# Expert routing rebuilt on the top-8 and match-replace instructions, and the tail of the expert pass reordered on TensorE

A Trainium2 kernel in raw Bass, reviewed for correctness before it was run.

## The reference

~~~python
import numpy as np
import jax
import jax.numpy as jnp
def _softmax(x, axis=-1):
    return jax.nn.softmax(x, axis=axis)
def _gelu(x):
    return jax.nn.gelu(x, approximate=True)
def _silu(x):
    return jax.nn.silu(x)
def _sigmoid(x):
    return jax.nn.sigmoid(x)
def _layernorm(x, axis=-1, eps=1e-05):
    m = jnp.mean(x, axis=axis, keepdims=True)
    v = jnp.var(x, axis=axis, keepdims=True)
    return (x - m) / jnp.sqrt(v + eps)
def _scatter_add(tgt, idx, src, axis=0):
    return tgt.at[idx].add(src)
def _segment_sum(src, seg, n):
    return jax.ops.segment_sum(src, seg, n)
kernel_name = 'mk_flamingo_gated_d1_seqx_r8_ab9dc0'
def setup_inputs(seed: int=0):
    np.random.seed(seed)
    _w = jnp.asarray
    def _rec_inputs():
        import jax
        import jax.numpy as jnp
        _rk = jax.random.key(seed)
        x = 7.22e-05 + 1 * jax.random.normal(jax.random.fold_in(_rk, 1), (64, 64, 128), jnp.float32)
        _lenS = 64 - jax.random.randint(jax.random.fold_in(_rk, 7), (64,), 0, max(1, 64 // 4) + 1, jnp.int32)
        _lenS2 = 64 - jax.random.randint(jax.random.fold_in(_rk, 8), (64,), 0, max(1, 64 // 4) + 1, jnp.int32)
        _ctx_1024P = jax.random.normal(jax.random.fold_in(_rk, 11), (64, 16, 128), jnp.float32)
        _ctx_1024c = jax.random.dirichlet(jax.random.fold_in(_rk, 511), 0.3 * jnp.ones((16,), jnp.float32), (64, 64))
        _ctx_1024t = jnp.einsum('bsk,bkd->bsd', _ctx_1024c, _ctx_1024P)
        _ctx_1024t = _ctx_1024t * jax.lax.rsqrt(jnp.mean(jnp.square(_ctx_1024t)) + 1e-12) * 0.953939
        ctx_1024 = 4.13588e-05 + 0.999923 * (_ctx_1024t + 0.3 * jax.random.normal(jax.random.fold_in(_rk, 611), (64, 64, 128), jnp.float32))
        _g = jax.random.normal(jax.random.fold_in(_rk, 9001), (2, 1), jnp.float32)
        _g = jnp.sign(_g) * jnp.maximum(jnp.abs(_g), 1.0) + (_g == 0) * 1.0
        g_xattn = _g[0]
        g_ffn = _g[1]
        return (x, ctx_1024, g_xattn, g_ffn)
    x, ctx_1024, g_xattn, g_ffn = _rec_inputs()
    def _L0_xattn_setup():
        import jax, jax.numpy as jnp
        import numpy as np
        N_HEADS = 16
        key = jax.random.key(seed)
        ks = jax.random.split(key, 12)
        B, L, D = (4, 256, 128)
        s = 1.0 / np.sqrt(D)
        return {'queries': jax.random.normal(ks[0], (B, L, D), dtype=jnp.float32), 'keys': jax.random.normal(ks[1], (B, L, D), dtype=jnp.float32), 'values': jax.random.normal(ks[2], (B, L, D), dtype=jnp.float32), 'Wq': jax.random.normal(ks[3], (D, D), dtype=jnp.float32) * s, 'bq': jnp.zeros((D,), dtype=jnp.float32), 'Wk': jax.random.normal(ks[4], (D, D), dtype=jnp.float32) * s, 'bk': jnp.zeros((D,), dtype=jnp.float32), 'Wv': jax.random.normal(ks[5], (D, D), dtype=jnp.float32) * s, 'bv': jnp.zeros((D,), dtype=jnp.float32), 'Wo': jax.random.normal(ks[6], (D, D), dtype=jnp.float32) * s, 'bo': jnp.zeros((D,), dtype=jnp.float32)}
    _L0_xattn_all = _L0_xattn_setup()
    _L0_xattn_in = {k: v for k, v in _L0_xattn_all.items() if k in ('Wq', 'bq', 'Wk', 'bk', 'Wv', 'bv', 'Wo', 'bo')}
    del _L0_xattn_all
    def _L0_ffn_setup():
        import jax, jax.numpy as jnp
        import numpy as np
        H, I, E_ROUTED, TOP_K = (128, 352, 7, 2)
        B, S = (4, 256)
        def _expert(h, g, u, d):
            return jnp.einsum('...i,hi->...h', jax.nn.silu(h @ g.T) * (h @ u.T), d)
        key = jax.random.key(seed)
        ks = jax.random.split(key, 10)
        sc = 0.02
        return {'x': jax.random.normal(ks[0], (B, S, H), dtype=jnp.float32), 'sg': jax.random.normal(ks[1], (I, H), dtype=jnp.float32) * sc, 'su': jax.random.normal(ks[2], (I, H), dtype=jnp.float32) * sc, 'sd': jax.random.normal(ks[3], (H, I), dtype=jnp.float32) * sc, 'rg': jax.random.normal(ks[4], (E_ROUTED, I, H), dtype=jnp.float32) * sc, 'ru': jax.random.normal(ks[5], (E_ROUTED, I, H), dtype=jnp.float32) * sc, 'rd': jax.random.normal(ks[6], (E_ROUTED, H, I), dtype=jnp.float32) * sc, 'wr': jax.random.normal(ks[7], (E_ROUTED, H), dtype=jnp.float32) * sc, 'rb': jnp.zeros((E_ROUTED,), dtype=jnp.float32)}
    _L0_ffn_all = _L0_ffn_setup()
    _L0_ffn_in = {k: v for k, v in _L0_ffn_all.items() if k in ('sg', 'su', 'sd', 'rg', 'ru', 'rd', 'wr', 'rb')}
    del _L0_ffn_all
    return {'x': x, 'ctx_1024': ctx_1024, 'g_xattn': g_xattn, 'g_ffn': g_ffn, 'L0_xattn_Wq': _L0_xattn_in['Wq'], 'L0_xattn_bq': _L0_xattn_in['bq'], 'L0_xattn_Wk': _L0_xattn_in['Wk'], 'L0_xattn_bk': _L0_xattn_in['bk'], 'L0_xattn_Wv': _L0_xattn_in['Wv'], 'L0_xattn_bv': _L0_xattn_in['bv'], 'L0_xattn_Wo': _L0_xattn_in['Wo'], 'L0_xattn_bo': _L0_xattn_in['bo'], 'L0_ffn_sg': _L0_ffn_in['sg'], 'L0_ffn_su': _L0_ffn_in['su'], 'L0_ffn_sd': _L0_ffn_in['sd'], 'L0_ffn_rg': _L0_ffn_in['rg'], 'L0_ffn_ru': _L0_ffn_in['ru'], 'L0_ffn_rd': _L0_ffn_in['rd'], 'L0_ffn_wr': _L0_ffn_in['wr'], 'L0_ffn_rb': _L0_ffn_in['rb']}
def reference(x, ctx_1024, g_xattn, g_ffn, L0_xattn_Wq, L0_xattn_bq, L0_xattn_Wk, L0_xattn_bk, L0_xattn_Wv, L0_xattn_bv, L0_xattn_Wo, L0_xattn_bo, L0_ffn_sg, L0_ffn_su, L0_ffn_sd, L0_ffn_rg, L0_ffn_ru, L0_ffn_rd, L0_ffn_wr, L0_ffn_rb):
    import jax
    import jax.numpy as jnp
    def _L0_xattn_ref(queries, keys, values, Wq, bq, Wk, bk, Wv, bv, Wo, bo):
        import jax, jax.numpy as jnp
        import numpy as np
        N_HEADS = 16
        B, L, D = queries.shape
        H = N_HEADS
        dk = D // H
        def split_heads(x):
            return x.reshape(B, L, H, dk).transpose(0, 2, 1, 3)
        q = split_heads(queries @ Wq + bq)
        k = split_heads(keys @ Wk + bk)
        v = split_heads(values @ Wv + bv)
        U = max(1, L // 2)
        q_norm = jnp.linalg.norm(q, axis=-1)
        _, idx = jax.lax.top_k(q_norm, U)
        idx_e = idx[..., None]
        q_s = jnp.take_along_axis(q, idx_e, axis=2)
        k_s = jnp.take_along_axis(k, idx_e, axis=2)
        v_s = jnp.take_along_axis(v, idx_e, axis=2)
        scores = jnp.einsum('bhud,bhwd->bhuw', q_s, k_s) / jnp.sqrt(jnp.float32(dk))
        attn = jax.nn.softmax(scores, axis=-1)
        context = jnp.einsum('bhuw,bhwd->bhud', attn, v_s)
        b_ix = jnp.arange(B)[:, None, None]
        h_ix = jnp.arange(H)[None, :, None]
        full = jnp.zeros((B, H, L, dk), dtype=context.dtype)
        full = full.at[b_ix, h_ix, idx, :].set(context)
        out = full.transpose(0, 2, 1, 3).reshape(B, L, D)
        return out @ Wo + bo
    def _L0_ffn_ref(x, sg, su, sd, rg, ru, rd, wr, rb):
        import jax, jax.numpy as jnp
        import numpy as np
        H, I, E_ROUTED, TOP_K = (128, 352, 7, 2)
        B, S = (4, 256)
        def _expert(h, g, u, d):
            return jnp.einsum('...i,hi->...h', jax.nn.silu(h @ g.T) * (h @ u.T), d)
        shared_out = _expert(x, sg, su, sd)
        logits = x @ wr.T + rb
        probs = jax.nn.softmax(logits, axis=-1)
        scores, idx = jax.lax.top_k(probs, TOP_K)
        scores = scores / scores.sum(axis=-1, keepdims=True)
        w = jnp.sum(scores[..., None] * jax.nn.one_hot(idx, E_ROUTED, dtype=x.dtype), axis=-2)
        out = shared_out
        for e in range(E_ROUTED):
            out = out + w[..., e:e + 1] * _expert(x, rg[e], ru[e], rd[e])
        return out
    x = x + jnp.tanh(g_xattn[0]) * _L0_xattn_ref(_layernorm(x, axis=-1), ctx_1024, ctx_1024, L0_xattn_Wq, L0_xattn_bq, L0_xattn_Wk, L0_xattn_bk, L0_xattn_Wv, L0_xattn_bv, L0_xattn_Wo, L0_xattn_bo)
    x = x + jnp.tanh(g_ffn[0]) * _L0_ffn_ref(_layernorm(x, axis=-1), L0_ffn_sg, L0_ffn_su, L0_ffn_sd, L0_ffn_rg, L0_ffn_ru, L0_ffn_rd, L0_ffn_wr, L0_ffn_rb)
    return x
_drawn_inputs = setup_inputs
def setup_inputs(seed=0):
    import zlib
    import numpy as np
    out = dict(_drawn_inputs(seed))
    spreads = {'L0_xattn_bq': (0.0, 0.1),
     'L0_xattn_bk': (0.0, 0.8),
     'L0_xattn_bv': (0.0, 0.1),
     'L0_xattn_bo': (0.0, 0.1),
     'L0_ffn_rb': (0.0, 0.8)}
    factors = {'L0_ffn_sg': 6.365,
     'L0_ffn_su': 6.19,
     'L0_ffn_sd': 6.239,
     'L0_ffn_rg': 8.0,
     'L0_ffn_ru': 8.0,
     'L0_ffn_rd': 8.0,
     'L0_ffn_wr': 8.0}
    for name, (base, spread) in spreads.items():
        noise = np.random.default_rng([zlib.crc32(name.encode()), seed]).standard_normal(out[name].shape)
        drawn = base * np.exp(spread * noise) if base else spread * noise
        out[name] = jnp.asarray(drawn.astype(out[name].dtype))
    for name, factor in factors.items():
        out[name] = (out[name] * factor).astype(out[name].dtype)
    return out
~~~

## The kernel before

This version passed the check below.

Parts that the change does not touch are left out, as marked.

~~~python
from contextlib import ExitStack
import concourse.bass as bass
from concourse import mybir
F32 = mybir.dt.float32
F32R = mybir.dt.float32r
BF16 = mybir.dt.bfloat16
ALU = mybir.AluOpType
ACT = mybir.ActivationFunctionType
AX = mybir.AxisListType
P = 128
D = 128
B, L = 64, 64
H, DK = 16, 8
U = L // 2
I = 352
E = 8
GB = 8
NG = B // GB
GT = GB * L
NT = GT // P
CH = [(0, 128), (128, 128), (256, 96)]
NC_ = len(CH)
NS = E * NC_
HS = 8
VW = DK + 1
def stages(batch_at, context_at):
    scores = {batch_at(b): b for b in range(GB)}
    context = {context_at(m): m for m in range(NT)}
    return {"queries": {n - 3: b for n, b in scores.items()}, "scores": scores,
            "transposes": {n + 1: b for n, b in scores.items()}, "probs": {n + 2: b for n, b in scores.items()},
            "context": context, "normalise": {n + 1: m for n, m in context.items()},
            "project": {n + 2: m for n, m in context.items()}}
BESIDE = stages(lambda b: 8 + 3 * (b // 2) + b % 2, lambda m: 11 + 3 * m)
ALONE = stages(lambda b: 8 + b, lambda m: 11 + 2 * m)
DOWN_AT = {8: 0, 10: 1, 12: 2, 14: 3, **{3 * e + 4: e for e in range(4, E - 1)}}
SPREAD_AT = {n - 1: e for n, e in DOWN_AT.items()}
WEIGH_AT = {n + 1: e for n, e in DOWN_AT.items()}
WT_AT = 6
GUP = 4
SPLIT_AT = {8 + 2 * k: k for k in range(GUP + NC_)}
BIG = 1e30
EPS = 1e-5
SCALE = float(DK) ** -0.5
def gated_block(nc, x, ctxT, gates, wq, bq, wk, bk, wv, bv, wo, bo, wgu, wd, wrT, rb, out):
    st = ExitStack()
    with st:
        def sb(name, shape, dt=F32):
            return st.enter_context(nc.sbuf_tensor(name, shape, dt))
        def sem(name):
            return st.enter_context(nc.semaphore(name))
        bank = [st.enter_context(nc.psum_tensor(f"bank{i}", [P, 512], F32)) for i in range(8)]
        ident = sb("ident", [P, P])
        quadpick = sb("quadpick", [P, GB, 4, L], BF16)
        picked = sb("picked", [P, GB, 4])
        quadmask = sb("quadmask", [P, 4])
        headsum = sb("headsum", [P, GB, P])
        rowmask = sb("rowmask", [P, 4])
        halfmask = sb("halfmask", [P, 2])
        pick16 = sb("pick16", [16, E, P], F32R)
        firstof = sb("firstof", [P, E - 1])
        negh = sb("negh", [P, NT])
        wq_sb, wk_sb, wv_sb, wo_sb = (sb(n, [P, D]) for n in ("wq_sb", "wk_sb", "wv_sb", "wo_sb"))
        bqk = sb("bqk", [P, 2])
        bv_b = sb("bv_b", [P, D])
        bv_rest = sb("bv_rest", [P, D])
        bv_part = sb("bv_part", [P, 3, D], BF16)
        bv_parts = sb("bv_parts", [P, D], BF16)
        ones = sb("ones", [P, P], BF16)
        bo_b = sb("bo_b", [P, D])
        tbo = sb("tbo", [P, D])
        rb_b = sb("rb_b", [P, E - 1])
        gate_in = sb("gate_in", [P, 2])
        tgate = sb("tgate", [P, 2])
        wr_sb = sb("wr_sb", [P, 8])
        wr_hi = sb("wr_hi", [P, 8], F32R)
        wr_lo = sb("wr_lo", [P, 8], F32R)
        GUW = E * 2 * I
        gu_hi = sb("gu_hi", [P, GUW], F32R)
        gu_lo = sb("gu_lo", [P, GUW], F32R)
        wd_hi = sb("wd_hi", [P, NC_, E * D], F32R)
        wd_lo = sb("wd_lo", [P, NC_, E * D], F32R)
        xg = sb("xg", [P, NT, D])
        xpb = sb("xpb", [P, NT, D])
        x2 = sb("x2", [P, NT, D])
        ctx = sb("ctx", [P, GB, 2, L])
# ... lines 86 to 103 left out
        seld = sb("seld", [P, 2, L])
        selP = sb("selP", [P, NT, H])
        vblk = sb("vblk", [P, GB * 8, 2, VW])
        mx = sb("mx", [P, 2, 8])
        prob = sb("prob", [P, 2, 8, L])
        pick16f = prob[0:16].rearrange("p s a k -> p (s a k)").rearrange("p (e n) -> p e n", e=E)
        probT = sb("probT", [P, 2, 512])
        rec = sb("rec", [P, 2, H])
        recs = sb("recs", [P, 2, H])
        cn = sb("cn", [P, 2, D])
        cnT = sb("cnT", [P, 2, D])
        xn2 = xn
        xhi = sb("xhi", [P, GT], F32R)
        xlo = sb("xlo", [P, GT], F32R)
        lg = sb("lg", [P, NT, 7])
        lt = sb("lt", [P, NT, 7])
        oh1 = sb("oh1", [P, NT, 7])
        oh2 = sb("oh2", [P, NT, 7])
        rs = sb("rs", [P, 8, NT])
        W = sb("W", [P, NT, 8])
        W16 = sb("W16", [P, NT, 16])
        whi = sb("whi", [P, NT, 8], F32R)
        WT = sb("WT", [16, GT], F32R)
        work = sb("work", [P, 6144])
        wB = work[:, 0:1024].rearrange("p (s t) -> p s t", s=2)
        acc = work[:, 1024:1536]
        yw = work[:, 1536:2048]
        lgT = qexp[0:8, 0:2].rearrange("p b r l -> p (b r l)")
        fin = work[:, 2048:2560].rearrange("p (m d) -> p m d", m=NT)
        x2keep = work[:, 2560:3072].rearrange("p (m d) -> p m d", m=NT)
        tg = work[:, 3072:4096].rearrange("p (s t) -> p s t", s=2)
        ag = work[:, 4096:5120].rearrange("p (s t) -> p s t", s=2)
        hg = work[:, 5120:6144].rearrange("p (s t) -> p s t", s=2)
# ... lines 137 to 140 left out
        c_ident = sem("c_ident")
        c_gp = sem("c_gp")
        c_masks = sem("c_masks")
        c_zero = sem("c_zero")
# ... lines 145 to 196 left out
        bn2_ok = sem("bn2_ok")
        mv2_ok = sem("mv2_ok")
        var2_ok = sem("var2_ok")
        rstd2_ok = sem("rstd2_ok")
        xn2_ok = sem("xn2_ok")
        xn2T_ps = sem("xn2T_ps")
        xhi_ok = sem("xhi_ok")
        lg_ps = sem("lg_ps")
        last_ok = sem("last_ok")
        lgT_ps = sem("lgT_ps")
        lgT_ok = sem("lgT_ok")
        lg_ok = sem("lg_ok")
        rt_ok = sem("rt_ok")
        dif_ok = sem("dif_ok")
        edif_ok = sem("edif_ok")
        w_ok = sem("w_ok")
        var_w = sem("var_w")
        wT_ps = sem("wT_ps")
        wT_ok = sem("wT_ok")
        wB_ps = sem("wB_ps")
        wB_ok = sem("wB_ok")
        g_ps = sem("g_ps")
        u_ps = sem("u_ps")
        t_ok = sem("t_ok")
        a_ok = sem("a_ok")
        h_ok = sem("h_ok")
        hi_ok = sem("hi_ok")
        lo_ok = sem("lo_ok")
        y_ps = sem("y_ps")
# ... lines 226 to 246 left out
        def raw_weights(k):
# ... lines 248 to 251 left out
            return work[0:CH[c][1], c * w:c * w + E * D]
        def split_weights(k, gate_up, down):
            if k < GUP:
                return gate_up[:, k * GUW // GUP:(k + 1) * GUW // GUP]
            return down[0:CH[k - GUP][1], k - GUP]
        x_v = x.rearrange("(t p) d -> p t d", p=P)
        out_v = out.rearrange("(t p) d -> p t d", p=P)
        @block.sync
        def _(sp):
# ... lines 261 to 273 left out
            def store(g):
                sp.wait_ge(fin_ok, 1)
                sp.dma_start(out_v[:, bass.ds(g * NT, NT), :], fin).then_inc(out_done, 16)
            def landed():
                sp.wait_ge(x_in, 16)
                sp.wait_ge(ctx_in, 32)
            load_x(0)
            for dst, src in ((wq_sb, wq), (wk_sb, wk), (wv_sb, wv), (wo_sb, wo)):
                sp.dma_start(dst[:], src).then_inc(wqkv_in, 16)
            load_ctx(0)
            for dst, src in ((bqk[:, 0:1], bq.unsqueeze(1)), (bqk[:, 1:2], bk.unsqueeze(1)),
                             (wr_sb[:, 0:7], wrT),
                             (bv_b[:], bv.unsqueeze(0).broadcast_to([P, D])),
                             (bo_b[:], bo.unsqueeze(0).broadcast_to([P, D])),
                             (rb_b[:], rb.unsqueeze(0).broadcast_to([P, 7])),
                             (gate_in[:], gates.unsqueeze(0).broadcast_to([P, 2]))):
                sp.dma_start(dst, src).then_inc(small_in, 16)
            for k in range(GUP):
                sp.dma_start(raw_weights(k), wgu[:, k * GUW // GUP:(k + 1) * GUW // GUP]).then_inc(gu_in[k], 16)
            next_group(1)
            for c, (c0, w) in enumerate(CH):
                sp.wait_ge(wgt_lo, c + 1)
                sp.dma_start(raw_weights(GUP + c).rearrange("p (e h) -> p e h", e=E),
                             wd[:, c0:c0 + w, :].rearrange("e i h -> i e h")).then_inc(wd_in[c], 16)
            sp.wait_ge(x_in, 32)
            sp.wait_ge(ctx_in, 64)
            meet(sp)
            next_group(2)
            landed()
# ... lines 303 to 313 left out
            sp.wait_ge(fin_ok, 2)
            sp.dma_start(out_v[:, (NG - 1) * NT:NG * NT, :], fin).then_inc(out_done, 16)
            sp.wait_ge(out_done, 32)
        @block.gpsimd
        def _(gp):
            gp.memset(ident[:], 0.0).then_inc(c_gp, 1)
            gp.memset(negh[:], -0.5).then_inc(c_gp, 1)
            gp.memset(wr_sb[:, 7:8], 0.0).then_inc(c_gp, 1)
            gp.wait_ge(c_gp, 3)
            gp.affine_select(out=ident[:], in_=ident[:], compare_op=ALU.not_equal, fill=1.0, base=0,
                             pattern=[[-1, P]], channel_multiplier=1).then_inc(c_ident, 1)
            def masks():
                gp.memset(headsum[:], 1.0).then_inc(c_gp, 1)
                gp.memset(pick16f, 0.0).then_inc(c_gp, 1)
                for e in range(E - 1):
                    gp.memset(firstof[:, e:e + 1], float(7 - e)).then_inc(c_gp, 1)
                gp.wait_ge(c_gp, 12)
                gp.affine_select(out=headsum[:], in_=headsum[:], compare_op=ALU.is_ge, fill=0.0, base=0,
                                 pattern=[[P, GB], [-DK, P]], channel_multiplier=1).then_inc(c_gp, 1)
                gp.wait_ge(c_gp, 13)
                gp.affine_select(out=headsum[:], in_=headsum[:], compare_op=ALU.is_ge, fill=0.0, base=DK - 1,
                                 pattern=[[-P, GB], [DK, P]], channel_multiplier=-1).then_inc(c_masks, 1)
                gp.affine_select(out=pick16f, in_=pick16f, compare_op=ALU.not_equal, fill=1.0, base=0,
                                 pattern=[[-1, E], [0, P]], channel_multiplier=1).then_inc(c_gp, 1)
                gp.wait_ge(c_gp, 14)
                gp.affine_select(out=pick16f, in_=pick16f, compare_op=ALU.not_equal, fill=1.0, base=-E,
                                 pattern=[[-1, E], [0, P]], channel_multiplier=1).then_inc(c_pick, 1)
            def expand_queries(b):
                gp.tensor_tensor(
                    qexp[:, b], q[:, b * L:(b + 1) * L].unsqueeze(1).broadcast_to([P, 4, L]),
                    rowmask[:].unsqueeze(2).broadcast_to([P, 4, L]), ALU.mult).then_inc(qexp_ok, 1)
            def attend(n, at):
                if n == 0:
                    gp.wait_ge(var_ok, 1)
                    gp.tensor_tensor(rstd[:], ve[:], negh[:], ALU.pow).then_inc(rstd_ok, 1)
                if n == 1:
                    gp.wait_ge(tbo_ok, 1)
                    gp.tensor_tensor(xpb[:], xg[:], tbo[:].unsqueeze(1).broadcast_to([P, NT, D]),
                                     ALU.add).then_inc(xpb_ok, 1)
                if n == 2:
                    gp.wait_ge(q_ok, 1)
# ... lines 355 to 360 left out
            def weights_lo(k):
                gp.wait_ge(wgt_hi, k + 1)
                gp.tensor_tensor(split_weights(k, gu_lo, wd_lo), raw_weights(k),
                                 split_weights(k, gu_hi, wd_hi).bitcast(F32), ALU.subtract).then_inc(wgt_lo, 1)
            def lo_part(n):
                w = CH[n % 3][1]
                gp.wait_ge(hi_ok, n + 1)
                gp.tensor_tensor(h_lo[0:w, n % HS], hg[0:w, n % 2], h_hi[0:w, n % HS].bitcast(F32),
                                 ALU.subtract).then_inc(lo_ok, 1)
            def add_expert(e):
                gp.wait_ge(yw_ok, e + 1)
                if e == 0:
                    gp.tensor_copy(acc, yw).then_inc(acc_ok, 1)
                else:
                    gp.wait_ge(acc_ok, e)
                    gp.tensor_tensor(acc, acc, yw, ALU.add).then_inc(acc_ok, 1)
            def iteration(experts, attention, finishing=False):
                at = BESIDE if experts else ALONE
                for n in range(NS):
                    if finishing and n == 0:
                        gp.tensor_tensor(acc, acc, yw, ALU.add).then_inc(last_ok, 1)
                    if attention and n == 0:
                        attend(0, at)
                    if experts and n >= 1:
                        lo_part(n - 1)
                    if experts and n in WEIGH_AT:
                        add_expert(WEIGH_AT[n])
                    if attention and n > 0:
                        attend(n, at)
                    if not experts and n in SPLIT_AT:
                        weights_lo(SPLIT_AT[n])
                if experts:
                    lo_part(NS - 1)
            masks()
            iteration(False, True)
# ... lines 396 to 404 left out
        def _(act):
            act.wait_ge(small_in, 16 * 7)
            act.activation(tgate[:], gate_in[:], ACT.Tanh).then_inc(tgate_ok, 1)
            def weights_hi(k):
                act.wait_ge(gu_in[k] if k < GUP else wd_in[k - GUP], 16)
                act.copy(split_weights(k, gu_hi, wd_hi), raw_weights(k)).then_inc(wgt_hi, 1)
            def spread_values(hv):
# ... lines 412 to 459 left out
            def exponentials(b):
                act.wait_ge(sub_ok, b + 1)
                act.activation(prob[:, b % 2], prob[:, b % 2], ACT.Exp, scale=SCALE).then_inc(exp_ok, 1)
            def iteration(experts, attention, finishing=False):
                at = BESIDE if experts else ALONE
                for n in range(NS):
                    if experts and n == 3:
                        if finishing:
                            act.wait_ge(fin_ok, 1)
                        act.copy(x2keep, x2[:]).then_inc(keep_ok, 1)
                    if attention and n in at["probs"]:
                        probT_copy(at["probs"][n])
                    if attention and n in at["project"]:
                        ctx_copy(at["project"][n])
                    if experts:
                        if n in DOWN_AT:
                            weight_copy(DOWN_AT[n])
                        gate_tanh(n)
                    if attention and n in at["transposes"]:
                        exponentials(at["transposes"][n])
                    if experts:
                        if n == 0:
                            act.wait_ge(lgT_ps, 1)
                            act.copy(lgT, bank[6][0:8, :]).then_inc(lgT_ok, 1)
                        if n >= 1:
                            round_h(n - 1)
                        if n == WT_AT:
                            act.wait_ge(wT_ps, 1)
                            act.copy(WT[:], bank[4][0:16, :]).then_inc(wT_ok, 1)
                        if n == 4:
                            act.wait_ge(dif_ok, 1)
                            act.activation(rs[:, 3], rs[:, 2], ACT.Exp).then_inc(edif_ok, 1)
                    if attention:
                        attend(n, at)
                    if not experts and n in SPLIT_AT:
                        weights_hi(SPLIT_AT[n])
                if experts:
                    weight_copy(E - 1)
                    round_h(NS - 1)
                if attention:
                    act.wait_ge(xn2T_ps, 1)
                    if experts:
                        act.wait_ge(u_ps, NS)
                    act.copy(xhi[:], bank[6][:]).then_inc(xhi_ok, 1)
            iteration(False, True)
            meet(act)
# ... lines 506 to 512 left out
        def _(dve):
# ... lines 514 to 524 left out
            def masks():
                dve.wait_ge(c_ident, 1)
                dve.tensor_reduce(picked[:], ident[:].rearrange("p (b j r) -> p b r j", b=GB, j=4), AX.X,
                                  ALU.add).then_inc(c_zero, 1)
                dve.tensor_reduce(quadmask[:], ident[:].rearrange("p (b j r) -> p j b r", b=GB, j=4), AX.XY,
                                  ALU.add).then_inc(c_zero, 1)
                dve.wait_ge(c_zero, 12)
                dve.tensor_copy(quadpick[:], picked[:].unsqueeze(3).broadcast_to([P, GB, 4, L])).then_inc(c_zero, 1)
                dve.wait_ge(c_masks, 1)
                dve.tensor_reduce(rowmask[:], headsum[:, 0, 0:H].rearrange("p (j r) -> p r j", r=4), AX.X,
                                  ALU.add).then_inc(rowmask_ok, 1)
                dve.wait_ge(c_pick, 1)
                dve.tensor_copy(pick16[:], pick16f).then_inc(pick_ok, 1)
            def first_stats():
# ... lines 539 to 545 left out
                dve.wait_ge(mv_ok, 1)
                dve.tensor_scalar(ve[:], mv[:, :, 1], EPS, None, ALU.add).then_inc(var_ok, 1)
            def first_norm():
                dve.wait_ge(rstd_ok, 1)
                for m in range(NT):
                    i = dve.tensor_scalar(xn[:, m], xg[:, m], mv[:, m, 0:1], rstd[:, m:m + 1],
                                          ALU.subtract, ALU.mult)
                i.then_inc(xn_ok, 1)
            def once():
                dve.wait_ge(small_in, 16 * 7)
                dve.wait_ge(tgate_ok, 1)
                dve.tensor_scalar(tbo[:], bo_b[:], tgate[:, 0:1], None, ALU.mult).then_inc(tbo_ok, 1)
                dve.wait_ge(c_gp, 3)
                dve.tensor_copy(wr_hi[:], wr_sb[:]).then_inc(wr_ok, 1)
                dve.wait_ge(wr_ok, 1)
                dve.tensor_tensor(wr_lo[:], wr_sb[:], wr_hi[:].bitcast(F32), ALU.subtract).then_inc(wr_ok, 1)
            def split_bias():
                rest = bv_b
                for k in range(3):
# ... lines 565 to 568 left out
                    if k < 2:
                        dve.tensor_tensor(bv_rest[:], rest[:], bv_part[:, k], ALU.subtract).then_inc(bv_split, 1)
                        dve.wait_ge(bv_split, 2 * k + 2)
                    rest = bv_rest
            def choose():
                dve.wait_ge(norm_ps, 1)
                src = bank[5][:, 0:L]
                for r in range(4):
                    dve.max(top8[:, r], src).then_inc(top_ok, 1)
                    dve.wait_ge(top_ok, 2 * r + 1)
                    dve.match_replace(rest[:, r], top8[:, r], src, -1.0).then_inc(top_ok, 1)
                    dve.wait_ge(top_ok, 2 * r + 2)
                    src = rest[:, r]
                dve.tensor_scalar(bias[:], src, 0.0, -BIG, ALU.is_ge, ALU.mult).then_inc(bias_ok, 1)
                dve.tensor_scalar(seld[:], src.unsqueeze(1).broadcast_to([P, 2, L]), 0.0, None,
                                  ALU.is_lt).then_inc(seld_ok, 1)
                dve.wait_ge(bias_ok, 1)
                dve.tensor_tensor(keybias[:], bias[:].unsqueeze(1).broadcast_to([P, 4, L]),
                                  quadmask[:].unsqueeze(2).broadcast_to([P, 4, L]), ALU.mult).then_inc(mask_ok, 1)
            def query_mask():
                dve.wait_ge(selT_ps, 1)
# ... lines 590 to 592 left out
            def normalise(m):
                dve.wait_ge(pv_ps, 2 * m + 2)
                c = bank[7][:, 0:H * VW].rearrange("p (n v) -> p n v", v=VW)
                dve.reciprocal(rec[:, m % 2], c[:, :, DK]).then_inc(rec_ok, 1)
                dve.wait_ge(rec_ok, m + 1)
                dve.wait_ge(selP_ok, 2)
                dve.tensor_tensor(recs[:, m % 2].rearrange("p (j c x) -> p j c x", j=4, c=2),
                                  rec[:, m % 2].rearrange("p (j c x) -> p j c x", j=4, c=2),
                                  selP[:, m].rearrange("p (j x c) -> p j c x", j=4, x=2),
                                  ALU.mult).then_inc(recs_ok, 1)
                dve.wait_ge(recs_ok, m + 1)
                if m >= 2:
                    dve.wait_ge(cT_ps, m - 1)
                dve.tensor_tensor(cn[:, m % 2].rearrange("p (n d) -> p n d", d=DK), c[:, :, 0:DK],
                                  recs[:, m % 2].unsqueeze(2).broadcast_to([P, H, DK]),
                                  ALU.mult).then_inc(cn_ok, 1)
            def residual(m, keeping):
                dve.wait_ge(o_ps, m + 1)
                dve.wait_ge(xpb_ok, 1)
                if keeping and m == 0:
                    dve.wait_ge(keep_ok, 1)
                dve.scalar_tensor_tensor(x2[:, m], bank[7][:, 0:D], tgate[:, 0:1], xpb[:, m],
                                         ALU.mult, ALU.add).then_inc(x2_ok, 1)
                dve.wait_ge(x2_ok, m + 1)
                dve.bn_stats(stats2[:, m], x2[:, m]).then_inc(bn2_ok, 1)
                dve.wait_ge(bn2_ok, m + 1)
                dve.bn_aggr(mv2[:, m], stats2[:, m]).then_inc(mv2_ok, 1)
            def softmax_shift(b):
                sc = bank[5][:].rearrange("p (n k) -> p n k", n=8)
                dve.wait_ge(s_ps, b + 1)
                dve.tensor_reduce(mx[:, b % 2], sc, AX.X, ALU.max).then_inc(mx_ok, 1)
                dve.wait_ge(mx_ok, b + 1)
                if b >= 2:
                    dve.wait_ge(pT_ps, b - 1)
                dve.tensor_tensor(prob[:, b % 2], sc, mx[:, b % 2].unsqueeze(2).broadcast_to([P, 8, L]),
                                  ALU.subtract).then_inc(sub_ok, 1)
            def second_var():
                dve.wait_ge(mv2_ok, NT)
                dve.tensor_scalar(ve2[:], mv2[:, :, 1], EPS, None, ALU.add).then_inc(var2_ok, 1)
            def second_norm():
                dve.wait_ge(rstd2_ok, 1)
                for m in range(NT):
                    i = dve.tensor_scalar(xn2[:, m], x2[:, m], mv2[:, m, 0:1], rstd2[:, m:m + 1],
                                          ALU.subtract, ALU.mult)
                i.then_inc(xn2_ok, 1)
            def take_logits():
                dve.wait_ge(lg_ps, 1)
                dve.tensor_tensor(lg[:], bank[6][:, 0:NT * 8].rearrange("p (m e) -> p m e", e=8)[:, :, 0:7],
                                  rb_b[:].unsqueeze(1).broadcast_to([P, NT, 7]), ALU.add).then_inc(lg_ok, 1)
            b7 = lambda a: a.unsqueeze(2).broadcast_to([P, NT, 7])
            m1, m2, dif, edif, den, w1, w2, v = (rs[:, i] for i in range(8))
            def pick_expert(top, pick, k):
                def step(i, ins):
                    ins.then_inc(rt_ok, 1)
                    dve.wait_ge(rt_ok, 5 * k + i)
                first = firstof[:].unsqueeze(1).broadcast_to([P, NT, 7])
                dve.wait_ge(lg_ok, k + 1)
                step(1, dve.tensor_reduce(top, lg[:], AX.X, ALU.max))
                step(2, dve.tensor_tensor(lt[:], lg[:], b7(top), ALU.is_equal))
                step(3, dve.tensor_tensor(lt[:], lt[:], first, ALU.mult))
                step(4, dve.tensor_reduce(v, lt[:], AX.X, ALU.max))
                step(5, dve.tensor_tensor(pick[:], lt[:], b7(v), ALU.is_equal))
            def first_expert():
                pick_expert(m1, oh1, 0)
                dve.scalar_tensor_tensor(lg[:], oh1[:], -BIG, lg[:], ALU.mult, ALU.add).then_inc(lg_ok, 1)
            def second_expert():
                pick_expert(m2, oh2, 1)
                dve.tensor_tensor(dif, m2, m1, ALU.subtract).then_inc(dif_ok, 1)
            def expert_weights():
                dve.wait_ge(edif_ok, 1)
                dve.tensor_scalar(den, edif, 1.0, 2.0, ALU.add, ALU.mult).then_inc(w_ok, 1)
                dve.wait_ge(w_ok, 1)
                dve.reciprocal(w1, den).then_inc(w_ok, 1)
                dve.wait_ge(w_ok, 2)
                dve.tensor_tensor(w2, edif, w1, ALU.mult).then_inc(w_ok, 1)
                dve.tensor_tensor(oh1[:], oh1[:], b7(w1), ALU.mult).then_inc(w_ok, 1)
                dve.wait_ge(w_ok, 4)
                dve.tensor_tensor(oh2[:], oh2[:], b7(w2), ALU.mult).then_inc(w_ok, 1)
                dve.wait_ge(w_ok, 5)
                dve.tensor_tensor(W[:, :, 1:8], oh1[:], oh2[:], ALU.add).then_inc(w_ok, 1)
                dve.wait_ge(w_ok, 6)
                dve.tensor_copy(whi[:], W[:]).then_inc(w_ok, 1)
                dve.wait_ge(w_ok, 7)
                dve.tensor_copy(W16[:, :, 0:8], whi[:].bitcast(F32))
                dve.tensor_tensor(W16[:, :, 8:16], W[:], whi[:].bitcast(F32), ALU.subtract).then_inc(var_w, 1)
            def weigh(e):
                dve.wait_ge(y_ps, e + 1)
                dve.wait_ge(wB_ok, e + 1)
                if e >= 1:
                    dve.wait_ge(acc_ok, e)
                dve.tensor_tensor(yw, bank[4][:], wB[:, e % 2], ALU.mult).then_inc(yw_ok, 1)
            def hidden(n):
                w = CH[n % 3][1]
                dve.wait_ge(t_ok, n + 1)
                dve.scalar_tensor_tensor(ag[0:w, n % 2], tg[0:w, n % 2], 1.0, bank[n % 2][0:w, :],
                                         ALU.add, ALU.mult).then_inc(a_ok, 1)
                dve.wait_ge(a_ok, n + 1)
                dve.wait_ge(u_ps, n + 1)
                if n >= 2:
                    dve.wait_ge(lo_ok, n - 1)
                dve.tensor_tensor(hg[0:w, n % 2], ag[0:w, n % 2], bank[2 + n % 2][0:w, :],
                                  ALU.mult).then_inc(h_ok, 1)
            def finish(k):
                dve.wait_ge(fT_ps, k)
# ... lines 697 to 699 left out
                dve.scalar_tensor_tensor(fin, bank[4][:].rearrange("p (m d) -> p m d", m=NT), tgate[:, 1:2],
                                         x2keep, ALU.mult, ALU.add).then_inc(fin_ok, 1)
            def attend(n, at):
                if n == 3:
# ... lines 704 to 712 left out
            def iteration(experts, attention, finishing):
                at = BESIDE if experts else ALONE
                for n in range(NS):
                    if attention and n == 0:
                        first_stats()
                    if attention and n in at["normalise"]:
                        normalise(at["normalise"][n])
                    if experts:
                        if n in WEIGH_AT:
                            weigh(WEIGH_AT[n])
                        if attention and n == NS - 1:
                            second_norm()
                        hidden(n)
                        if n == 1:
                            take_logits()
                        if n == 2 and finishing:
                            finish(1)
                        if n == 2:
                            first_expert()
                        if n == 4:
                            second_expert()
                        if n == 5:
                            expert_weights()
                    elif n == NS - 1:
                        second_norm()
                    if attention and n == 0:
                        first_norm()
                    if attention:
                        if not experts and n == 1:
                            once()
                            masks()
                            split_bias()
                        attend(n, at)
                if attention:
                    dve.wait_ge(xhi_ok, 1)
                    dve.tensor_tensor(xlo[:], bank[6][:], xhi[:].bitcast(F32), ALU.subtract)
                if experts:
                    weigh(E - 1)
            dve.wait_ge(x_in, 16)
# ... lines 752 to 761 left out
        def _(pe):
            def values(hv):
                if hv:
                    pe.wait_ge(vblk_ok, 2)
                else:
                    pe.wait_ge(k_ok, 4)
                for b in range(4):
# ... lines 769 to 773 left out
            def scores(b):
                pe.wait_ge(qexp_ok, b + 1)
                if b == 0:
                    pe.wait_ge(mask_ok, 1)
                else:
                    pe.wait_ge(sub_ok, b)
                for pp in range(2):
# ... lines 781 to 787 left out
            def prob_transposes(b):
                pe.wait_ge(exp_ok, b + 1)
                if b == 0:
                    pe.wait_ge(selP_ok, 2)
                else:
                    pe.wait_ge(pT_ok, b)
                for j in range(4):
# ... lines 795 to 797 left out
            def context(b):
                pe.wait_ge(pT_ok, b + 1)
                pe.wait_ge(vblk_ok, 2 * (b // 4) + 2)
                if b == 0:
                    pe.wait_ge(vblk_ok, 4)
                elif b % 2 == 0:
                    pe.wait_ge(x2_ok, b // 2)
                r = slice(64 * (b % 2), 64 * (b % 2) + 64)
# ... lines 806 to 812 left out
            def project(m):
                pe.wait_ge(cT_ok, m + 1)
                pe.matmul(bank[7][:, 0:D], cnT[:, m % 2], wo_sb[:], start=True, stop=True).then_inc(o_ps, 1)
            def second_transposes():
                pe.wait_ge(xn2_ok, 1)
                pe.wait_ge(pT_ok, GB)
# ... lines 819 to 827 left out
                for m in range(NT):
                    i = pe.transpose(bank[6][:, m * 8:(m + 1) * 8], lgT[:, m * P:(m + 1) * P], ident[0:8, 0:8])
                i.then_inc(lg_ps, 1)
            def weight_transposes():
                pe.wait_ge(var_w, 1)
                for m in range(NT):
                    i = pe.transpose(bank[4][0:16, m * P:(m + 1) * P], W16[:, m], ident[:])
                i.then_inc(wT_ps, 1)
            def spread_weight(e):
                if e == 0:
                    pe.wait_ge(wT_ok, 1)
                else:
                    pe.wait_ge(yw_ok, e)
                pe.matmul(bank[4][:], pick16[:, e], WT[:], start=True, stop=True).then_inc(wB_ps, 1)
            def gate_up(n):
                e, c = n // 3, n % 3
                c0, w = CH[c]
                if n >= 2:
                    pe.wait_ge(h_ok, n - 1)
                for part, (bk_, sem_) in enumerate(((n % 2, g_ps), (2 + n % 2, u_ps))):
                    o = (e * 2 + part) * I + c0
                    for k, (wt, xx) in enumerate(((gu_hi, xhi), (gu_hi, xlo), (gu_lo, xhi))):
                        i = pe.matmul(bank[bk_][0:w, :], wt[:, o:o + w], xx[:], start=k == 0, stop=k == 2)
                    i.then_inc(sem_, 1)
            def down(e):
                pe.wait_ge(wB_ok, e + 1)
                for c in range(3):
                    pe.wait_ge(lo_ok, 3 * e + c + 1)
                    w = CH[c][1]
                    sl = (3 * e + c) % HS
                    for k, (wt, hh) in enumerate(((wd_hi, h_hi), (wd_hi, h_lo), (wd_lo, h_hi))):
                        i = pe.matmul(bank[4][:], wt[0:w, c, e * D:(e + 1) * D], hh[0:w, sl],
                                      start=c == 0 and k == 0, stop=c == 2 and k == 2)
                i.then_inc(y_ps, 1)
            def sum_transposes(k):
                if k > 1:
                    pe.wait_ge(acc_ok, E)
                for m in range(NT):
                    i = pe.transpose(bank[4][:, m * P:(m + 1) * P], acc[:, m * P:(m + 1) * P], ident[:])
                i.then_inc(fT_ps, 1)
            def attend(n, at):
                if n == 1:
# ... lines 870 to 891 left out
                    scores(at["scores"][n])
                if n in at["normalise"]:
                    ctx_transpose(at["normalise"][n])
                if n in at["project"]:
                    project(at["project"][n])
                if n in at["context"]:
                    context(2 * at["context"][n])
                    context(2 * at["context"][n] + 1)
                if n in at["transposes"]:
                    prob_transposes(at["transposes"][n])
            def iteration(experts, attention, finishing):
                at = BESIDE if experts else ALONE
                for n in range(NS):
                    if experts:
                        gate_up(n)
                        if n == 0:
                            logits()
                        if n == 1:
                            logit_transposes()
                            if finishing:
                                pe.wait_ge(last_ok, 1)
                                sum_transposes(1)
                        if n == WT_AT:
                            if finishing:
                                pe.wait_ge(fin_ok, 1)
                            weight_transposes()
                        if n in DOWN_AT:
                            down(DOWN_AT[n])
                    if attention:
                        if experts and n == 2:
                            pe.wait_ge(lg_ok, 1)
                        if not experts:
                            if n == 3:
                                pe.wait_ge(c_masks, 1)
                            if n == 5:
                                pe.wait_ge(bv_ok, 3)
                            if n == 8:
                                pe.wait_ge(c_zero, 13)
                        attend(n, at)
                    if experts and n in SPREAD_AT:
                        spread_weight(SPREAD_AT[n])
                if attention:
                    second_transposes()
                if experts:
                    spread_weight(E - 1)
                    down(E - 1)
            pe.wait_ge(c_ident, 1)
            pe.wait_ge(wqkv_in, 64)
            pe.wait_ge(ctx_in, 32)
            iteration(False, True, False)
            meet(pe)
            pe.wait_ge(wr_ok, 2)
            pe.wait_ge(pick_ok, 1)
            pe.wait_ge(wgt_lo, GUP + NC_)
            iteration(True, True, False)
            meet(pe)
            with pe.Fori(2, NG):
                iteration(True, True, True)
                meet(pe)
            iteration(True, False, True)
            pe.wait_ge(yw_ok, E)
            sum_transposes(2)
def kernel(**inputs):
# ... lines 955 to 959 left out
    heads = np.arange(D).reshape(4, 2, 2, DK).transpose(0, 2, 1, 3).reshape(-1)
    gate = np.concatenate([a["L0_ffn_sg"][None], a["L0_ffn_rg"]])
    up = np.concatenate([a["L0_ffn_su"][None], a["L0_ffn_ru"]])
    down = np.concatenate([a["L0_ffn_sd"][None], a["L0_ffn_rd"]])
    arrays = {
        "x": a["x"].reshape(B * L, D),
# ... lines 966 to 969 left out
        "wgu": np.stack([gate, up], 1).transpose(3, 0, 1, 2).reshape(D, -1),
        "wd": down.transpose(0, 2, 1),
        "wrT": a["L0_ffn_wr"].T, "rb": a["L0_ffn_rb"],
    }
    arrays = {k: np.ascontiguousarray(v) for k, v in arrays.items()}
    nc = bacc.Bacc("TRN2", target_bir_lowering=False, num_devices=1)
    args = [nc.dram_tensor(f"in_{k}", v.shape, _mybir.dt.from_np(v.dtype), kind="ExternalInput").ap()
            for k, v in arrays.items()]
    y = nc.dram_tensor("out_y", (B * L, D), _mybir.dt.float32, kind="ExternalOutput").ap()
# ... lines 979 to 982 left out
~~~

## The change

The router now pads its logits to eight columns and finds the two best experts with one `max` and one `match_replace` per token tile. This replaces two rounds of reduce, compare and first-index selection. All eight shifted logits are exponentiated on ScalarE, masked to the two picks, summed and normalised, so the vector chain is shorter and finishes by step 4. On TensorE the last `spread_weight` moves between the gate and up halves of the last `gate_up`, and `second_transposes` moves inside the last `down`, so that waits overlap with matmuls.

~~~diff
--- before.py
+++ after.py
@@ -38,8 +38,9 @@
 WT_AT = 6
 GUP = 4
 SPLIT_AT = {8 + 2 * k: k for k in range(GUP + NC_)}
 BIG = 1e30
+HUGE = 1e38
 EPS = 1e-5
 SCALE = float(DK) ** -0.5
 def gated_block(nc, x, ctxT, gates, wq, bq, wk, bk, wv, bv, wo, bo, wgu, wd, wrT, rb, out):
     st = ExitStack()
@@ -56,9 +57,8 @@
         headsum = sb("headsum", [P, GB, P])
         rowmask = sb("rowmask", [P, 4])
         halfmask = sb("halfmask", [P, 2])
         pick16 = sb("pick16", [16, E, P], F32R)
-        firstof = sb("firstof", [P, E - 1])
         negh = sb("negh", [P, NT])
         wq_sb, wk_sb, wv_sb, wo_sb = (sb(n, [P, D]) for n in ("wq_sb", "wk_sb", "wv_sb", "wo_sb"))
         bqk = sb("bqk", [P, 2])
         bv_b = sb("bv_b", [P, D])
@@ -67,9 +67,9 @@
         bv_parts = sb("bv_parts", [P, D], BF16)
         ones = sb("ones", [P, P], BF16)
         bo_b = sb("bo_b", [P, D])
         tbo = sb("tbo", [P, D])
-        rb_b = sb("rb_b", [P, E - 1])
+        rb_b = sb("rb_b", [P, E])
         gate_in = sb("gate_in", [P, 2])
         tgate = sb("tgate", [P, 2])
         wr_sb = sb("wr_sb", [P, 8])
         wr_hi = sb("wr_hi", [P, 8], F32R)
@@ -114,13 +114,16 @@
         cnT = sb("cnT", [P, 2, D])
         xn2 = xn
         xhi = sb("xhi", [P, GT], F32R)
         xlo = sb("xlo", [P, GT], F32R)
-        lg = sb("lg", [P, NT, 7])
-        lt = sb("lt", [P, NT, 7])
-        oh1 = sb("oh1", [P, NT, 7])
-        oh2 = sb("oh2", [P, NT, 7])
-        rs = sb("rs", [P, 8, NT])
+        lg = sb("lg", [P, NT, 8])
+        ltop = sb("ltop", [P, NT, 8])
+        ltwo = sb("ltwo", [P, NT, 8])
+        lmark = sb("lmark", [P, NT, 8])
+        ldif = sb("ldif", [P, NT, 8])
+        lpick = sb("lpick", [P, NT, 8])
+        lsum = sb("lsum", [P, NT])
+        lrec = sb("lrec", [P, NT])
         W = sb("W", [P, NT, 8])
         W16 = sb("W16", [P, NT, 16])
         whi = sb("whi", [P, NT, 8], F32R)
         WT = sb("WT", [16, GT], F32R)
@@ -207,9 +210,9 @@
         lgT_ok = sem("lgT_ok")
         lg_ok = sem("lg_ok")
         rt_ok = sem("rt_ok")
         dif_ok = sem("dif_ok")
-        edif_ok = sem("edif_ok")
+        exps_ok = sem("exps_ok")
         w_ok = sem("w_ok")
         var_w = sem("var_w")
         wT_ps = sem("wT_ps")
         wT_ok = sem("wT_ok")
@@ -284,9 +287,9 @@
             for dst, src in ((bqk[:, 0:1], bq.unsqueeze(1)), (bqk[:, 1:2], bk.unsqueeze(1)),
                              (wr_sb[:, 0:7], wrT),
                              (bv_b[:], bv.unsqueeze(0).broadcast_to([P, D])),
                              (bo_b[:], bo.unsqueeze(0).broadcast_to([P, D])),
-                             (rb_b[:], rb.unsqueeze(0).broadcast_to([P, 7])),
+                             (rb_b[:, 0:7], rb.unsqueeze(0).broadcast_to([P, 7])),
                              (gate_in[:], gates.unsqueeze(0).broadcast_to([P, 2]))):
                 sp.dma_start(dst, src).then_inc(small_in, 16)
             for k in range(GUP):
                 sp.dma_start(raw_weights(k), wgu[:, k * GUW // GUP:(k + 1) * GUW // GUP]).then_inc(gu_in[k], 16)
@@ -324,19 +327,19 @@
                              pattern=[[-1, P]], channel_multiplier=1).then_inc(c_ident, 1)
             def masks():
                 gp.memset(headsum[:], 1.0).then_inc(c_gp, 1)
                 gp.memset(pick16f, 0.0).then_inc(c_gp, 1)
-                for e in range(E - 1):
-                    gp.memset(firstof[:, e:e + 1], float(7 - e)).then_inc(c_gp, 1)
-                gp.wait_ge(c_gp, 12)
+                gp.memset(rb_b[:, 7:8], -BIG).then_inc(c_gp, 1)
+                gp.memset(ltwo[:], -3 * HUGE).then_inc(c_gp, 1)
+                gp.wait_ge(c_gp, 7)
                 gp.affine_select(out=headsum[:], in_=headsum[:], compare_op=ALU.is_ge, fill=0.0, base=0,
                                  pattern=[[P, GB], [-DK, P]], channel_multiplier=1).then_inc(c_gp, 1)
-                gp.wait_ge(c_gp, 13)
+                gp.wait_ge(c_gp, 8)
                 gp.affine_select(out=headsum[:], in_=headsum[:], compare_op=ALU.is_ge, fill=0.0, base=DK - 1,
                                  pattern=[[-P, GB], [DK, P]], channel_multiplier=-1).then_inc(c_masks, 1)
                 gp.affine_select(out=pick16f, in_=pick16f, compare_op=ALU.not_equal, fill=1.0, base=0,
                                  pattern=[[-1, E], [0, P]], channel_multiplier=1).then_inc(c_gp, 1)
-                gp.wait_ge(c_gp, 14)
+                gp.wait_ge(c_gp, 9)
                 gp.affine_select(out=pick16f, in_=pick16f, compare_op=ALU.not_equal, fill=1.0, base=-E,
                                  pattern=[[-1, E], [0, P]], channel_multiplier=1).then_inc(c_pick, 1)
             def expand_queries(b):
                 gp.tensor_tensor(
@@ -485,11 +488,11 @@
                             round_h(n - 1)
                         if n == WT_AT:
                             act.wait_ge(wT_ps, 1)
                             act.copy(WT[:], bank[4][0:16, :]).then_inc(wT_ok, 1)
-                        if n == 4:
+                        if n == 3:
                             act.wait_ge(dif_ok, 1)
-                            act.activation(rs[:, 3], rs[:, 2], ACT.Exp).then_inc(edif_ok, 1)
+                            act.activation(ldif[:], ldif[:], ACT.Exp).then_inc(exps_ok, 1)
                     if attention:
                         attend(n, at)
                     if not experts and n in SPLIT_AT:
                         weights_hi(SPLIT_AT[n])
@@ -636,44 +639,38 @@
                                           ALU.subtract, ALU.mult)
                 i.then_inc(xn2_ok, 1)
             def take_logits():
                 dve.wait_ge(lg_ps, 1)
-                dve.tensor_tensor(lg[:], bank[6][:, 0:NT * 8].rearrange("p (m e) -> p m e", e=8)[:, :, 0:7],
-                                  rb_b[:].unsqueeze(1).broadcast_to([P, NT, 7]), ALU.add).then_inc(lg_ok, 1)
-            b7 = lambda a: a.unsqueeze(2).broadcast_to([P, NT, 7])
-            m1, m2, dif, edif, den, w1, w2, v = (rs[:, i] for i in range(8))
-            def pick_expert(top, pick, k):
-                def step(i, ins):
-                    ins.then_inc(rt_ok, 1)
-                    dve.wait_ge(rt_ok, 5 * k + i)
-                first = firstof[:].unsqueeze(1).broadcast_to([P, NT, 7])
-                dve.wait_ge(lg_ok, k + 1)
-                step(1, dve.tensor_reduce(top, lg[:], AX.X, ALU.max))
-                step(2, dve.tensor_tensor(lt[:], lg[:], b7(top), ALU.is_equal))
-                step(3, dve.tensor_tensor(lt[:], lt[:], first, ALU.mult))
-                step(4, dve.tensor_reduce(v, lt[:], AX.X, ALU.max))
-                step(5, dve.tensor_tensor(pick[:], lt[:], b7(v), ALU.is_equal))
-            def first_expert():
-                pick_expert(m1, oh1, 0)
-                dve.scalar_tensor_tensor(lg[:], oh1[:], -BIG, lg[:], ALU.mult, ALU.add).then_inc(lg_ok, 1)
-            def second_expert():
-                pick_expert(m2, oh2, 1)
-                dve.tensor_tensor(dif, m2, m1, ALU.subtract).then_inc(dif_ok, 1)
+                dve.tensor_tensor(lg[:], bank[6][:, 0:NT * 8].rearrange("p (m e) -> p m e", e=8),
+                                  rb_b[:].unsqueeze(1).broadcast_to([P, NT, 8]), ALU.add).then_inc(lg_ok, 1)
+            def pick_experts():
+                dve.wait_ge(lg_ok, 1)
+                for m in range(NT):
+                    i = dve.max(ltop[:, m], lg[:, m])
+                i.then_inc(rt_ok, 1)
+                dve.wait_ge(rt_ok, 1)
+                dve.tensor_copy(ltwo[:, :, 0:2], ltop[:, :, 0:2]).then_inc(rt_ok, 1)
+                dve.tensor_tensor(ldif[:], lg[:], ltop[:, :, 0:1].broadcast_to([P, NT, 8]),
+                                  ALU.subtract).then_inc(dif_ok, 1)
+                dve.wait_ge(rt_ok, 2)
+                for m in range(NT):
+                    i = dve.match_replace(lmark[:, m], ltwo[:, m], lg[:, m], 3 * HUGE)
+                i.then_inc(rt_ok, 1)
             def expert_weights():
-                dve.wait_ge(edif_ok, 1)
-                dve.tensor_scalar(den, edif, 1.0, 2.0, ALU.add, ALU.mult).then_inc(w_ok, 1)
+                dve.wait_ge(rt_ok, 3)
+                dve.wait_ge(exps_ok, 1)
+                dve.scalar_tensor_tensor(lpick[:], lmark[:], HUGE, ldif[:], ALU.is_ge, ALU.mult).then_inc(w_ok, 1)
                 dve.wait_ge(w_ok, 1)
-                dve.reciprocal(w1, den).then_inc(w_ok, 1)
+                dve.tensor_reduce(lsum[:], lpick[:], AX.X, ALU.add).then_inc(w_ok, 1)
                 dve.wait_ge(w_ok, 2)
-                dve.tensor_tensor(w2, edif, w1, ALU.mult).then_inc(w_ok, 1)
-                dve.tensor_tensor(oh1[:], oh1[:], b7(w1), ALU.mult).then_inc(w_ok, 1)
+                dve.reciprocal(lrec[:], lsum[:]).then_inc(w_ok, 1)
+                dve.wait_ge(w_ok, 3)
+                dve.scalar_tensor_tensor(W[:, :, 1:8], lpick[:, :, 0:7], 0.5,
+                                         lrec[:].unsqueeze(2).broadcast_to([P, NT, 7]),
+                                         ALU.mult, ALU.mult).then_inc(w_ok, 1)
                 dve.wait_ge(w_ok, 4)
-                dve.tensor_tensor(oh2[:], oh2[:], b7(w2), ALU.mult).then_inc(w_ok, 1)
+                dve.tensor_copy(whi[:], W[:]).then_inc(w_ok, 1)
                 dve.wait_ge(w_ok, 5)
-                dve.tensor_tensor(W[:, :, 1:8], oh1[:], oh2[:], ALU.add).then_inc(w_ok, 1)
-                dve.wait_ge(w_ok, 6)
-                dve.tensor_copy(whi[:], W[:]).then_inc(w_ok, 1)
-                dve.wait_ge(w_ok, 7)
                 dve.tensor_copy(W16[:, :, 0:8], whi[:].bitcast(F32))
                 dve.tensor_tensor(W16[:, :, 8:16], W[:], whi[:].bitcast(F32), ALU.subtract).then_inc(var_w, 1)
             def weigh(e):
                 dve.wait_ge(y_ps, e + 1)
@@ -727,12 +724,10 @@
                             take_logits()
                         if n == 2 and finishing:
                             finish(1)
                         if n == 2:
-                            first_expert()
+                            pick_experts()
                         if n == 4:
-                            second_expert()
-                        if n == 5:
                             expert_weights()
                     elif n == NS - 1:
                         second_norm()
                     if attention and n == 0:
@@ -838,9 +833,9 @@
                     pe.wait_ge(wT_ok, 1)
                 else:
                     pe.wait_ge(yw_ok, e)
                 pe.matmul(bank[4][:], pick16[:, e], WT[:], start=True, stop=True).then_inc(wB_ps, 1)
-            def gate_up(n):
+            def gate_up(n, between=None):
                 e, c = n // 3, n % 3
                 c0, w = CH[c]
                 if n >= 2:
                     pe.wait_ge(h_ok, n - 1)
@@ -848,11 +843,15 @@
                     o = (e * 2 + part) * I + c0
                     for k, (wt, xx) in enumerate(((gu_hi, xhi), (gu_hi, xlo), (gu_lo, xhi))):
                         i = pe.matmul(bank[bk_][0:w, :], wt[:, o:o + w], xx[:], start=k == 0, stop=k == 2)
                     i.then_inc(sem_, 1)
-            def down(e):
+                    if between is not None and part == 0:
+                        between()
+            def down(e, between=None):
                 pe.wait_ge(wB_ok, e + 1)
                 for c in range(3):
+                    if between is not None and c == 2:
+                        between()
                     pe.wait_ge(lo_ok, 3 * e + c + 1)
                     w = CH[c][1]
                     sl = (3 * e + c) % HS
                     for k, (wt, hh) in enumerate(((wd_hi, h_hi), (wd_hi, h_lo), (wd_lo, h_hi))):
@@ -902,9 +901,9 @@
             def iteration(experts, attention, finishing):
                 at = BESIDE if experts else ALONE
                 for n in range(NS):
                     if experts:
-                        gate_up(n)
+                        gate_up(n, (lambda: spread_weight(E - 1)) if n == NS - 1 else None)
                         if n == 0:
                             logits()
                         if n == 1:
                             logit_transposes()
@@ -929,13 +928,12 @@
                                 pe.wait_ge(c_zero, 13)
                         attend(n, at)
                     if experts and n in SPREAD_AT:
                         spread_weight(SPREAD_AT[n])
-                if attention:
+                if experts:
+                    down(E - 1, second_transposes if attention else None)
+                elif attention:
                     second_transposes()
-                if experts:
-                    spread_weight(E - 1)
-                    down(E - 1)
             pe.wait_ge(c_ident, 1)
             pe.wait_ge(wqkv_in, 64)
             pe.wait_ge(ctx_in, 32)
             iteration(False, True, False)
~~~

## The check

The check is the build for the chip, then a run in the instruction-level simulator with its race detector on. The run must end, and the outputs must be finite and agree with the reference within bounds. The ways it can end:

A. it passes
B. a data race: two accesses to the same memory (SBUF, PSUM or DRAM) that nothing orders, a PSUM bank conflict among them
C. a semaphore race: a wait that different increments can meet, or an increment or clear that is not ordered with a wait and can change what the wait sees
D. deadlock or hang: instructions wait on each other for ever, whether the build finds the cycle, the simulator stops, or the run times out
E. NaN or inf turns up in an output or on the way
F. wrong values: finite, but they differ from the reference by more than the check allows
G. a read of memory that was never written or still holds another tile's data, or an access out of bounds
H. the build refuses the kernel: no space, an operand or instruction that the hardware rules do not allow, or a check of the builder such as low-precision accumulation
I. the chip stops the program with an error

## The review, before the run

The riskiest part is the new TensorE order at the end of a trip.

**Cycle check.** `gate_up(23)` issues the gate matmuls, increments `g_ps` to 24, and then calls `spread_weight(7)`, which waits `yw_ok >= 7`.
- That value comes from `weigh(6)`, placed by `WEIGH_AT[23]` ahead of `second_norm` and `hidden(23)`. It needs `y_ps` 7 (`down(6)` at step 22), `wB_ok` 7 and `acc_ok` 6. None depends on the up half of step 23.
- Of TensorE's step 23, ScalarE's `gate_tanh(23)` needs only `g_ps` 24, already issued. `round_h(22)` and `lo_part(22)` can therefore proceed.

`down(7, second_transposes)` then waits in this order:
- `wB_ok` 8, from `weight_copy(7)`, which ScalarE issues before its `xn2T_ps` wait.
- `lo_ok` 22 and 23, from `lo_part(21)` and `lo_part(22)`.
- `xn2_ok` and `pT_ok`, inside the transposes.
- `lo_ok` 24, which goes back through `round_h(23)` and `hidden(23)` to `u_ps` 24, issued earlier.

VectorE waits `xhi_ok` before `weigh(7)`. That needs the transposes, which precede the `lo_ok` 24 wait. No cycle is found.

**Banks.** `spread_weight(7)` overwrites bank 4 only after `weigh(6)` has read it. `down(7)` overwrites it only after `wB_ok` 8. The accumulation in bank 4 stays open while the transposes write bank 6. The Trainium skill's PSUM page limits the clearing of written-bits to the bank a starting matmul writes, so the partial sum survives. `xhi` is rewritten only after `u_ps` reaches `NS`, and `xlo` after `xhi_ok`. With attention off, `between` is None in `down`.

**Pool counts.** There are three early increments, then `headsum`, `pick16f`, `rb_b[:, 7:8]` and `ltwo`, which makes 7. The first select makes 8 and the `pick16f` select 9. The waits are 7, 8 and 9. The memsets reach VectorE through `c_masks` and `c_pick`, which its `masks()` waits on. The bias DMA writes columns 0 to 6 and the memset column 7, so they do not overlap.

**Router semaphores per trip.**
- `lg_ok` is 1. The old second increment is gone, and so is its visible waiter; TensorE still waits for 1.
- `rt_ok` counts max, copy and match-replace, with waits at 1, 2 and 3. Only the last of four same-engine instructions increments, as in `second_norm`.
- `dif_ok` is raised by VectorE at step 2, after `hidden(2)` and `finish(1)`. ScalarE takes it at step 3, whose `round_h(2)` already needs `hidden(2)`.
- `exps_ok` is waited at VectorE step 4. Of ScalarE's step 3, `hidden(3)` needs only `gate_tanh(3)`, which precedes the exponential.
- `w_ok` runs 1 to 5, each value waited. `var_w` arrives before `WT_AT` = 6.

**Reads of unwritten data.** Logit column 7 exists: `wr_sb[:, 7:8]` is zero, `lgT` has eight rows, and the transpose writes eight columns per tile. `ltwo` is fully memset before its first two columns are replaced. `W` column 0 is set elsewhere and untouched.

**Numerics.** `3 * HUGE` is 3e38, below the fp32 maximum of about 3.4e38. The filler -3e38 never equals a logit, because the padded one is near -1e30. The exponential of about -1e30 is 0, and the attention mask already relies on that. The marks pass `is_ge` 1e38 only at the two matched positions. The sum is about 1 or more. The result is 0.5·e/(sum), equal to the former 1/(2(1+e)) and e/(2(1+e)). Ties mark first occurrences, as `top_k` does.

**Shapes and space.** `max` sees exactly eight elements. `lpick[:, :, 0:7]` matches `W[:, :, 1:8]` and the seven-wide `lrec` broadcast. SBUF grows by about 200 bytes per partition, and my estimate of the total leaves several KiB free.

**Least trust.** The reordered `down(7)` deserves the least, since it holds an open group across four foreign waits. Next are unseen lines that might still wait on the old counts of `c_gp` or `lg_ok`.

Chances: A 88%, B 3%, C 1%, D 3%, E 1%, F 2%, G 0.5%, H 1%, I 0.5%.

Forecast: A.

## The result

The version passed the check.

## Why

The version holds because each moved wait is still fed by work that stands earlier on every engine involved, and because the padded router has every column written before use. Two runs are shown: the version before and this one both passed. No run with a part left out is shown, so every broken variant below is not run.

**The last spread.** On TensorE the order is `down(6)` at step 22, the gate half of `gate_up(23)`, `spread_weight(7)`, then the up half.
- The spread waits for `yw_ok` 7. VectorE raises it in `weigh(6)`, at step 23 ahead of `hidden(23)`, the step's only consumer of the up half.
- `weigh(6)` needs `y_ps` 7 from `down(6)`, which is already issued.
- The same wait means bank 4 has been read before `pe.matmul(bank[4][:], pick16[:, e], WT[:]` overwrites it.
- One step earlier would deadlock: inside `gate_up(22)` the wait for `yw_ok` 7 would stand before `down(6)`, whose `y_ps` increment `weigh(6)` needs.

**The transposes inside `down(7)`.** They come before the wait for `lo_ok` 24.
- VectorE raises `xn2_ok` in `second_norm()`, which precedes `hidden(23)`.
- ScalarE runs `weight_copy(E - 1)` and `round_h(NS - 1)` before it waits on `xn2T_ps`, so neither side needs the other's later work.
- `act.wait_ge(u_ps, NS)` keeps `xhi` whole until the last up matmuls have read it. `xlo` is rewritten only after `xhi_ok`.
- The group in bank 4 stays open while bank 6 is written. By the Trainium skill's PSUM page, a starting write clears written-bits only in its own bank. Transposes into bank 4 at this point would overwrite the partial sum.
- `SPREAD_AT` covers experts 0 to 6, so expert 7 is spread once per trip. With attention off, `down` gets `None`.

**Pool counts.** Three early increments plus four memsets make 7, the first select makes 8 and the first `pick16f` select makes 9. The waits are 7, 8 and 9. An old wait for 12 would never be met, because the seven `firstof` memsets are gone.

**Router.**
- `rt_ok` goes to 1, 2 and 3, and `w_ok` to 5, with each value waited for.
- The exponential waits for `dif_ok` at ScalarE step 3. VectorE raises it at step 2.
- VectorE waits for `exps_ok` at step 4, and `var_w` follows it before TensorE's step 6.

**Padding.**
- `gp.memset(rb_b[:, 7:8], -BIG)` keeps the eighth column out of the top two. A pad left at logit 0 could win against negative logits.
- `gp.memset(ltwo[:], -3 * HUGE)` fills the six spare search values with a number no logit equals. Passing `ltop` itself would mark all eight columns.
- Both memsets reach VectorE through `c_masks`.

**Numbers.** `3 * HUGE` is 3e38, which is finite in fp32. The pad's exponential is 0 and its mark is below `HUGE`, so it adds nothing to `lsum`. The factor 0.5 keeps the halving that `den` used to carry; without it the routed weights would double.

**Not settled.** The result does not show whether any token had tied logits, so the tie order of `match_replace` is not settled here. The gain in time is also not shown. That the per-trip counts start again at zero rests on lines that are left out.

## On a chip

The simulator pass does not settle the exponential: the Trainium skill's page on ScalarE activation tables describes piecewise cubics with saturation segments, and no run shown exercises the pad near -1e30 on silicon. Nothing shown tests the tie behaviour of `match_replace` on a chip, or whether the reordered tail saves time.

## The review in hindsight

The forecast was right, and the deciding step was the end-of-trip trace. The review showed that `yw_ok` 7 needs nothing from the up half of step 23, and that the transposes stand before the wait for `lo_ok` 24 and need nothing after it. The recount of `c_gp` to 7, 8 and 9 closed the likeliest slip in the setup.

Three statements went further than the visible code. "my estimate of the total leaves several KiB free" gives no sum, and part of the allocation list is left out. The growth of 200 bytes is exact by the declared shapes: 832 bytes of new or resized buffers replace 632. The claim that "the attention mask already relies on that" cannot be confirmed from the visible lines, since the matmuls that use `keybias` are left out. "Ties mark first occurrences, as `top_k` does" states an instruction's behaviour without a line or page behind it. None of the three changed the outcome.

## What to carry to other kernels

When a wait moves earlier in one engine's stream, list what raises its semaphore and check that none of it needs an instruction now standing after the wait. When setup instructions are removed, recount every later wait on their semaphore. When data is padded to an instruction's fixed width, check that each pad value is written, cannot be selected and adds zero to any sum. Before an accumulation group is left open across other matmuls or transposes, check which banks and quadrants each of them writes and clears.
